# A change to a kernel

A Trainium2 kernel in Tile for eight cores. Each change is traced through the code before it is run; then its result is given, and at the end why.

## The inputs

From the reference program:

~~~python
kernel_name = 'mk_cond_seq_d2_seqx_r4_6b415d'
~~~

The reference program's inputs, by name, type and shape, before any split over the cores:

~~~text
x: bfloat16 [32, 64, 256]
cond_256: bfloat16 [32, 64]
L0_cond_norm_w: bfloat16 [256, 64]
L0_cond_up_w: bfloat16 [2048, 256]
L0_cond_down_w: bfloat16 [256, 1024]
L1_cond_Wd: bfloat16 [128, 256]
L1_cond_bd: bfloat16 [128]
L1_cond_Wu: bfloat16 [256, 128]
L1_cond_bu: bfloat16 [256]
L1_cond_Wdd: bfloat16 [32768, 64]
L1_cond_bdd: bfloat16 [32768]
L1_cond_Wdu: bfloat16 [32768, 64]
L1_cond_bdu: bfloat16 [32768]
~~~

## The kernel

This version passes the check below.

~~~python
from concourse import mybir, bass
from concourse.libnrt import PhysicalAddress, logical_to_physical_core_id
from concourse.kernels.custom_comms.operand import get_peer_info
BF = mybir.dt.bfloat16
F16 = mybir.dt.float16
F32 = mybir.dt.float32
AF = mybir.ActivationFunctionType
ALU = mybir.AluOpType
AX = mybir.AxisListType
CORES = ("core_a", "core_b", "hbm")
def input_shard_spec():
    return {
        "x": (CORES, None, None),
        "L0_cond_up_w": (CORES, None),
        "L0_cond_down_w": (None, CORES),
        "L1_cond_Wdd": (CORES, None),
        "L1_cond_bdd": (CORES,),
        "L1_cond_Wdu": (CORES, None),
        "L1_cond_bdu": (CORES,),
        "L1_cond_Wd": (CORES, None),
        "L1_cond_Wu": (CORES, None),
    }
def kernel(tc, ins, outs):
    nc = tc.nc
    with tc.sbuf_pool(name="sb", bufs=1) as sb, tc.psum_pool(name="ps", bufs=8) as ps:
        with tc.manual_schedule():
            body(tc, nc, ins, outs[0], sb, ps)
def body(tc, nc, ins, out, sb, ps):
    V, S, G, T = nc.vector, nc.scalar, nc.gpsimd, nc.tensor
    groups = [list(range(8))]
    def tile(shape, dt, name):
        return sb.tile(shape, dt, name=name)
    zz = tile([128, 512], BF, "zz")
    def bank(dt=F32, fill=0, n=512):
        b = ps.tile([128, 512], F32, name="bk")
        for _ in range(fill):
            T.matmul(b[:, 0:n], zz[:, 0:128], zz[:, 0:n], start=True, stop=True)
        return b[:] if dt is F32 else b[:].bitcast(dt)
    xn = tile([128, 2, 256], BF, "xn")
    dnat = tile([128, 2, 128], BF, "dnat")
    upn = tile([128, 2, 256], BF, "upn")
    wdn = tile([128, 32, 64], BF, "wdn")
    wun = tile([128, 8, 4, 64], BF, "wun")
    bwd = tile([128, 256], BF, "bwd")
    bwu = tile([128, 128], BF, "bwu")
    bdn = tile([128, 1], BF, "bdn")
    bub = tile([128, 256], BF, "bub")
    cn = tile([32, 64], BF, "cn")
    nwn = tile([128, 2, 64], BF, "nwn")
    ld = nc.sync.dma_start
    ld(out=upn[:], in_=ins["L0_cond_up_w"].rearrange("(k p) d -> p k d", p=128))
    ld(out=xn[:], in_=ins["x"].rearrange("b s d -> (b s) d").rearrange("(t p) d -> p t d", p=128))
    wdl = ins["L1_cond_Wdd"].rearrange("(p t) h -> p t h", p=128)
    ld(out=wdn[:, 0:16], in_=wdl[:, 0:16])
    ld(out=nwn[:], in_=ins["L0_cond_norm_w"].rearrange("(p c) h -> p c h", c=2))
    ld(out=cn[:], in_=ins["cond_256"][:, :])
    ld(out=dnat[:], in_=ins["L0_cond_down_w"].rearrange("(p c) f -> p c f", c=2))
    V.memset(zz[:], 0.0)
    ident = tile([128, 128], BF, "ident")
    G.memset(ident[:], 0.0)
    G.affine_select(out=ident[:], in_=ident[:], pattern=[[-1, 128]], compare_op=ALU.not_equal,
                    fill=1.0, base=0, channel_multiplier=1)
    mhalf = tile([128, 2], F32, "mhalf")
    V.memset(mhalf[:], -0.5)
    gw = tile([128, 1], F32, "gw")
    S.activation(gw[:], mhalf[:, 0:1], AF.Gelu)
    cblk = tile([128, 64], BF, "cblk")
    V.memset(cblk[:], 0.0)
    ones = tile([128, 128], F32, "ones")
    V.memset(ones[:], 1.0)
    mag = tile([128, 2], F32, "mag")
    V.memset(mag[:, 0:1], -1536.0)
    V.memset(mag[:, 1:2], 1536.0)
    identh = tile([128, 128], F16, "identh")
    V.tensor_copy(identh[:], ident[:])
    ident10 = tile([128, 128], BF, "ident10")
    V.tensor_scalar(ident10[:], ident[:], 10.0, None, op0=ALU.mult)
    for pad in (bwd, bwu):
        V.memset(pad[:], 0.0)
    pid = V.partition_id()
    upT = tile([128, 2, 8, 2, 128], BF, "upT")
    rsum_all = tile([128, 8, 1], F32, "rsum_all")
    tT = tile([128, 8, 256], BF, "tT")
    wdT = tile([128, 8, 32, 4], BF, "wdT")
    wuT = tile([128, 8, 32, 4], BF, "wuT")
    every = [tile([128, 8, 256], BF, "every%d" % t) for t in range(2)]
    with tc.collective(replica_groups=groups, sems=8,
                       shared_outs=[upT[:], rsum_all[:], tT[:], wdT[:], wuT[:], every[0][:], every[1][:]]) as cc:
        s_u0, s_u1, s_rs, s_t, s_wd, s_wu, s_o4, s_o5 = cc.sems
        s_o = (s_u0, s_u1, s_rs, s_t, s_o4, s_o5)
        upm = tile([128, 2, 2, 128], BF, "upm")
        def up_send(k):
            sem = (s_u0, s_u1)[k]
            inc = cc.remote_dma_broadcast_einops(
                upT[:, k].rearrange("p r c f -> p r (c f)"), upm[:, k].rearrange("p c f -> p (c f)"),
                remote_sem=sem, repeat="R p f -> S p R f")
            cc.wait_inc(sem, inc, acquire=[upT[:, k]])
        for k in range(2):
            ptu = bank(BF, fill=(9, 0)[k], n=256)
            for c in range(2):
                T.transpose(ptu[:, c * 128:(c + 1) * 128], upn[:, k].rearrange("p (m c) -> p c m", c=2)[:, c], ident[:])
            (V.tensor_copy, S.copy)[k](upm[:, k].rearrange("p c f -> p (c f)"), ptu[:, 0:256])
        up_send(0)
        st = {}
        wdnT = tile([128, 2048], BF, "wdnT")
        def wd_transpose(lo, hi, fill=0, n=512):
            st["wd", lo] = pt1 = bank(BF, fill=fill, n=n)
            for k, j in enumerate(range(lo, hi)):
                T.transpose(pt1[:, k * 128:(k + 1) * 128], wdn[:, 2 * j:2 * j + 2, :].rearrange("p t h -> p (t h)"),
                            ident[:])
        def wd_evac(lo, hi, eng):
            n = hi - lo
            eng(wdnT[:].rearrange("p (q j) -> p q j", j=16)[:, :, lo:hi],
                st["wd", lo][:, 0:n * 128].rearrange("p (j q) -> p q j", j=n))
        ptx = bank(BF)
        for t in range(2):
            for c in range(2):
                T.transpose(ptx[:, (t * 2 + c) * 128:(t * 2 + c + 1) * 128],
                            xn[:, t].rearrange("p (m c) -> p c m", c=2)[:, c], ident[:])
        xTp = tile([128, 2, 2, 128], BF, "xTp")
        V.tensor_copy(xTp[:].rearrange("p t g k -> p (t g k)"), ptx[:, 0:512])
        ms = tile([128, 2], F32, "ms")
        sq = tile([128, 256], BF, "sq")
        for t in range(2):
            S.activation(sq[:], xn[:, t, :], AF.Square, accum_out=ms[:, t:t + 1])
        ptn = bank(BF, fill=1)
        ptc = bank(BF)
        for c in range(2):
            T.transpose(ptn[0:64, c * 128:c * 128 + 128], nwn[:, c, :], ident[:])
        for g in range(2):
            T.transpose(ptc[g * 64:(g + 1) * 64, 0:32], cn[:], ident[0:32, 0:32])
        rsum = tile([128, 1], F32, "rsum")
        V.tensor_reduce(rsum[:], dnat[:], axis=AX.XY, op=ALU.add, apply_absolute_value=True)
        inc = cc.remote_dma_broadcast_einops(rsum_all[:], rsum[:], remote_sem=s_rs, repeat="R p f -> S p R f")
        cc.wait_inc(s_rs, inc, acquire=[rsum_all[:]])
        for g in range(2):
            V.tensor_copy(cblk[g * 64:(g + 1) * 64, g * 32:(g + 1) * 32], ptc[g * 64:(g + 1) * 64, 0:32])
        nwT = tile([64, 256], BF, "nwT")
        S.copy(nwT[:], ptn[0:64, 0:256])
        wd_transpose(0, 4)
        pscale = bank()
        for c in range(2):
            T.matmul(pscale[:, c * 32:c * 32 + 32], nwT[:, c * 128:(c + 1) * 128], cblk[0:64, 0:32],
                     start=True, stop=True)
        wd_transpose(4, 8)
        up_send(1)
        G.memset(wdn[0:1, 16, 0:2], 0.0)
        G.memset(wun[:, 0, 0, 0:2], 0.0)
        ld(out=wdn[:, 16:32], in_=wdl[:, 16:32])
        wuv = ins["L1_cond_Wdu"].rearrange("(dl d4 n ni) h -> d4 n dl (ni h)", d4=4, dl=8, ni=4)
        for d4 in range(4):
            ld(out=wun[d4 * 32:(d4 + 1) * 32].rearrange("p dl ni h -> p dl (ni h)"), in_=wuv[d4])
        ld(out=bwd[0:16, :], in_=ins["L1_cond_Wd"][:, :])
        ld(out=bwd[16:32, :], in_=ins["L1_cond_bdd"].rearrange("(n d) -> n d", d=256))
        ld(out=bwu[0:32, :], in_=ins["L1_cond_Wu"][:, :])
        ld(out=bwu[32:64, :], in_=ins["L1_cond_bdu"].rearrange("(d n) -> d n", n=128))
        ld(out=bub[:], in_=ins["L1_cond_bu"][:].unsqueeze(0).broadcast_to([128, 256]))
        ld(out=bdn[:], in_=ins["L1_cond_bd"][:].unsqueeze(1))
        mse = tile([128, 2], F32, "mse")
        G.tensor_scalar(mse[:], ms[:], 1.0 / 256.0, 1e-6, op0=ALU.mult, op1=ALU.add)
        rs = tile([128, 2], F32, "rs")
        G.tensor_tensor(rs[:], mse[:], mhalf[:], op=ALU.pow)
        h = tile([128, 2, 1024], BF, "h")
        am2 = tile([128, 2, 2], F32, "am2")
        flo = tile([128, 2], F32, "flo")
        G.tensor_tensor(flo[:], mse[:], rs[:], op=ALU.mult)
        G.tensor_scalar(flo[:], flo[:], 1e-5 / 127.0, 0.0, op0=ALU.mult, op1=ALU.add)
        xsT = tile([128, 2, 2, 128], BF, "xsT")
        for t in range(2):
            for c in range(2):
                V.scalar_tensor_tensor(
                    out=xsT[:, t, c].rearrange("p (b s) -> p b s", b=2),
                    in0=pscale[:, bass.ds(pid * 4 + (c * 32 + 2 * t), 2)].unsqueeze(2).broadcast_to([128, 2, 64]),
                    scalar=1.0, in1=xTp[:, t, c].rearrange("p (b s) -> p b s", b=2), op0=ALU.add, op1=ALU.mult)
        xb = tile([128, 2, 256], BF, "xb")
        seld = tile([128, 16], BF, "seld")
        selu = tile([128, 32], BF, "selu")
        bdf = tile([128, 1], F32, "bdf")
        g_ = tile([128, 2, 2, 512], BF, "g_")
        pgs, pvs = {}, {}
        def up_mm(gate, t, k, fill=0):
            p = bank(fill=fill)
            (pgs if gate else pvs)[t, k] = p
            for c in range(2):
                T.matmul(p.rearrange("p (r f) -> p r f", r=4), xsT[:, t, c, :],
                         upT[:, k, gate * 4:gate * 4 + 4, c, :], start=(c == 0), stop=(c == 1))
        def gelu(t, a):
            S.activation(g_[:, t, a, :], pgs[t, a], AF.Gelu, scale=rs[:, t:t + 1])
        def val_copy(t, a):
            v = tile([128, 512], BF, "v%d%d" % (t, a))
            S.copy(v[:], pvs[t, a])
            pvs[t, a] = v[:]
        def mul(t, a, eng=V):
            eng.tensor_tensor(h[:, t, a * 512:(a + 1) * 512], pvs[t, a], g_[:, t, a, :], op=ALU.mult)
        def red(t, a, eng=V):
            eng.tensor_reduce(am2[:, t, a:a + 1], h[:, t, a * 512:(a + 1) * 512], axis=AX.X, op=ALU.max,
                            apply_absolute_value=True)
        wm = tile([128, 1], F32, "wm")
        rsw = tile([128, 2], F32, "rsw")
        tmine = tile([128, 256], BF, "tmine")
        tclip = tile([128, 2, 128], F32, "tclip")
        tern = tile([128, 2, 128], F16, "tern")
        def weight_sum():
            st["rtot"] = rtot = tile([128, 1], F32, "rtot")
            V.tensor_reduce(rtot[:], rsum_all[:], axis=AX.XY, op=ALU.add)
        def weight_mean():
            pm = bank()
            T.matmul(pm[:, 0:1], ones[:], st["rtot"][:], start=True, stop=True)
            V.tensor_scalar(wm[:], pm[:, 0:1], 1.0 / (256.0 * 1024.0), 1e-5, op0=ALU.mult, op1=ALU.max)
            st["ws"] = ws = tile([128, 1], F32, "ws")
            V.reciprocal(ws[:], wm[:])
            G.tensor_scalar(rsw[:], rs[:], wm[:, 0:1], 0.0, op0=ALU.mult, op1=ALU.add)
        def ternary(step):
            if step == 0:
                V.tensor_scalar(tclip[:], dnat[:], st["ws"][:, 0:1], 1.0, op0=ALU.mult, op1=ALU.min)
            else:
                G.tensor_scalar(tern[:], tclip[:], -1.0, 1536.0, op0=ALU.max, op1=ALU.add)
        def tern_transpose():
            ptt = bank(F16)
            for c in range(2):
                T.transpose(ptt[:, c * 128:(c + 1) * 128], tern[:, c, :], identh[:])
            st["ptt"] = ptt
        def tern_evac():
            V.tensor_scalar(tmine[:], st["ptt"][:, 0:256], -1536.0, None, op0=ALU.add)
            inc = cc.remote_dma_broadcast_einops(tT[:], tmine[:], remote_sem=s_t, repeat="R p f -> S p R f")
            cc.wait_inc(s_t, inc, acquire=[tT[:]])
        wunT = tile([128, 16, 32, 4], BF, "wunT")
        wdS = tile([128, 8, 32, 4], BF, "wdS")
        wuS = tile([128, 8, 32, 4], BF, "wuS")
        bduT = tile([128, 32], BF, "bduT")
        def base_mm():
            pb = st["pb"]
            o = pb[:, 0:16].rearrange("p (n g) -> p g n", g=2)
            for g in range(2):
                T.matmul(o[:, g], bwd[:].rearrange("n (m g) -> n g m", g=2)[:, g], seld[:, 8:16], start=True, stop=True)
            T.matmul(pb[:, 16:32], bwu[:], selu[:, 0:16], start=True, stop=True)
            S.copy(bduT[:], pb[:, 0:32])
        def wd_base():
            ph = st["pwd", 0]
            pv = ph.rearrange("p (k g b) -> p g k b", g=2, b=32)
            for g in range(2):
                T.matmul(pv[:, g], bwd[:].rearrange("n (m g) -> n g m", g=2)[:, g],
                         seld[:, 0:8].unsqueeze(2).broadcast_to([128, 8, 32]), start=(g == 0), stop=False)
        def wd_mm(nh):
            if nh:
                st["pwd", 1] = bank()
            ph = st["pwd", nh]
            for k in range(8):
                n = nh * 8 + k
                T.matmul(ph[:, k * 64:(k + 1) * 64], wdnT[:, n * 128:(n + 1) * 128], cblk[:], start=(nh == 1),
                         stop=(nh == 1 or k == 7))
        def wds_evac(nh):
            part = wdS[:, :, nh * 16:(nh + 1) * 16, :]
            ph = st["pwd", nh].rearrange("p (k s b) -> p s k b", s=8, b=4)
            if nh:
                V.tensor_tensor(part, ph, bduT[:, 0:16].unsqueeze(1).unsqueeze(3).broadcast_to([128, 8, 16, 4]),
                                op=ALU.add)
            else:
                S.copy(part, ph)
        def wd_send():
            inc = cc.remote_dma_broadcast_einops(
                wdT[:].rearrange("p r k b -> p r (k b)"), wdS[:].rearrange("p s k b -> p s (k b)"),
                remote_sem=s_wd, rearrange="R P S F -> S P R F")
            cc.wait_inc(s_wd, inc, acquire=[wdT[:]])
        def wu_transpose(dlh):
            st["wu", dlh] = pt1 = bank(BF)
            for g in range(2):
                for ni in range(4):
                    T.transpose(pt1[g * 64:(g + 1) * 64, ni * 128:(ni + 1) * 128], wun[:, 2 * dlh + g, ni, :], ident[:])
        def wunt_evac(dlh):
            S.copy(wunT[:, dlh * 4:dlh * 4 + 4].rearrange("p d n i -> p i d n"),
                st["wu", dlh][:, 0:512].rearrange("p (i d n) -> p i d n", i=4, d=4))
        def wu_base():
            st["pwu", 1] = ph = bank()
            T.matmul(ph.rearrange("p (d b) -> p d b", b=32), bwu[:],
                     selu[:, 16:32].unsqueeze(2).broadcast_to([128, 16, 32]), start=True, stop=False)
        def wu_mm(dh):
            if dh == 0:
                st["pwu", 0] = bank()
            ph = st["pwu", dh].rearrange("p (l g d b) -> p l d g b", l=2, g=2, b=32)
            for k in range(8):
                l, d4 = k // 4, k % 4
                T.matmul(ph[:, l, d4], wunT[:, (dh * 2 + l) * 4 + d4].rearrange("p n i -> p (n i)"), cblk[:],
                         start=(dh == 0), stop=(dh == 0 or k == 7))
        def wu_evac(dh):
            ph = st["pwu", dh].rearrange("p (d s b) -> p s d b", s=8, b=4)
            o = wuS[:, :, dh * 16:(dh + 1) * 16, :]
            if dh:
                S.copy(o, ph)
            else:
                V.tensor_tensor(o, ph, bduT[:, 16:32].unsqueeze(1).unsqueeze(3).broadcast_to([128, 8, 16, 4]), op=ALU.add)
        def wu_send():
            inc = cc.remote_dma_broadcast_einops(
                wuT[:].rearrange("p r d b -> p r (d b)"), wuS[:].rearrange("p s d b -> p s (d b)"),
                remote_sem=s_wu, rearrange="R P S F -> S P R F")
            cc.wait_inc(s_wu, inc, acquire=[wuT[:]])
        wdTv = wdT[:].rearrange("p r (n g) b -> p g b (r n)", g=2)
        wuTv = wuT[:].rearrange("p r d b -> p b (r d)")
        qT = tile([128, 2, 8, 128], BF, "qT")
        def x_bias(t):
            G.tensor_tensor(xb[:, t], xn[:, t], bub[:], op=ALU.add)
        def floor(t):
            pre = tile([128, 1], F32, "pre%d" % t)
            V.scalar_tensor_tensor(out=pre[:], in0=am2[:, t, 0:1], scalar=1.0 / 127.0, in1=flo[:, t:t + 1],
                                   op0=ALU.mult, op1=ALU.max)
            st["pre", t] = pre
        def scales(t):
            amc = tile([128, 1], F32, "amc%d" % t)
            V.tensor_scalar(amc[:], am2[:, t, 1:2], 1.0 / 127.0, st["pre", t][:, 0:1], op0=ALU.mult, op1=ALU.max)
            st["amc", t] = amc
        def recip(t):
            st["qs", t] = qs = tile([128, 1], F32, "qs%d" % t)
            V.reciprocal(qs[:], st["amc", t][:])
        def quant(t, eng=V):
            st["q", t] = q = tile([128, 1024], F16, "q%d" % t)
            eng.tensor_scalar(q[:], h[:, t], st["qs", t][:, 0:1], 1536.0, op0=ALU.mult, op1=ALU.add)
        def q_transpose(t, k):
            st["pq", t, k] = ptq = bank(F16)
            for c in range(4):
                T.transpose(ptq[:, c * 128:(c + 1) * 128],
                            st["q", t][:, k * 512 + c * 128:k * 512 + (c + 1) * 128], identh[:])
        def q_evac(t, k, act=0):
            o = qT[:, t, k * 4:k * 4 + 4].rearrange("p c k -> p (c k)")
            if act:
                S.activation(o, st["pq", t, k][:, 0:512], AF.Identity, bias=mag[:, 0:1])
            else:
                V.tensor_scalar(o, st["pq", t, k][:, 0:512], -1536.0, None, op0=ALU.add)
        def ys_row(t):
            st["ys", t] = ys = tile([128, 1], BF, "ys%d" % t)
            G.tensor_tensor(ys[:], st["amc", t][:], rsw[:, t:t + 1], op=ALU.mult)
        def ys_spread(t):
            pr = bank()
            T.matmul(pr[:, 0:128], st["ys", t][:].broadcast_to([128, 128]), ident[:], start=True, stop=True)
            st["pr", t] = pr
        def ysr(t):
            st["ysr", t] = r = tile([128, 128], F32, "ysr%d" % t)
            S.copy(r[:], st["pr", t][:, 0:128])
        def down(t, g):
            st["py", t, g] = py = bank()
            for c in range(8):
                T.matmul(py[:, 0:128], tT[:, c % 4 * 2 + c // 4, g * 128:(g + 1) * 128], qT[:, t, c, :],
                         start=(c == 0), stop=(c == 7))
        z = tile([128, 2, 128], BF, "z")
        zp = tile([128, 2, 2, 128], BF, "zp")
        dnp = tile([128, 2, 384], BF, "dnp")
        def down_scale(g):
            V.tensor_tensor(z[:, g], st["py", 0, g][:, 0:128], st["ysr", 0][:], op=ALU.mult)
        def down_half(b, g):
            if g == 0:
                st["ph", b] = bank()
            for c in range(8):
                T.matmul(st["ph", b][:, g * 64:(g + 1) * 64], tT[:, c % 4 * 2 + c // 4, g * 128:(g + 1) * 128],
                         qT[:, 1, c, b * 64:(b + 1) * 64], start=(c == 0), stop=(c == 7))
        def half_scale(b):
            V.tensor_tensor(zp[:, b, :, b * 64:(b + 1) * 64], st["ph", b][:, 0:128].rearrange("p (g k) -> p g k", g=2),
                            st["ysr", 1][:, b * 64:(b + 1) * 64].unsqueeze(1).broadcast_to([128, 2, 64]), op=ALU.mult)
        def ad_down(part, gs=(0, 1)):
            if part == 0:
                st["pd"] = bank()
            pd, r = st["pd"], (xTp[:, 0] if part == 0 else z)
            for g in gs:
                for b in range(2):
                    T.matmul(pd[:, b * 64:(b + 1) * 64], wdTv[:, g, b, :], r[:, g, b * 64:(b + 1) * 64],
                             start=(part == 0 and b == 0 and g == 0), stop=(part == 1 and b == 1 and g == 1))
        def half_down(b, part):
            if part == 0:
                st["pd", b] = bank()
            r = xTp[:, 1] if part == 0 else zp[:, b]
            for g in range(2):
                T.matmul(st["pd", b][:, 0:64], wdTv[:, g, 2 + b, :], r[:, g, b * 64:(b + 1) * 64],
                         start=(part == 0 and g == 0), stop=(part == 1 and g == 1))
        def ad_relu():
            S.activation(dnp[:, 0].rearrange("p (b k) -> p b k", b=2)[:, :, 0:64],
                         st["pd"][:, 0:128].rearrange("p (b k) -> p b k", b=2), AF.Relu, bias=bdf[:, 0:1], scale=0.1)
        def half_relu(b):
            S.activation(dnp[:, 1, b * 192:b * 192 + 64], st["pd", b][:, 0:64], AF.Relu, bias=bdf[:, 0:1], scale=0.1)
        def residual(key, y):
            st["pu", key] = pu = bank()
            puv = pu[:, 0:256].rearrange("p (m g) -> p g m", g=2)
            for g in range(2):
                T.matmul(puv[:, g], y[:, g], ident10[:], start=(g == 0), stop=False)
        def ad_up(key, t, bs):
            for b in bs:
                T.matmul(st["pu", key][:, 0:256], dnp[:, t, b * 128:(b + 1) * 128], wuTv[:, 2 * t + b, :],
                         start=False, stop=(b == bs[-1]))
        def out_sum(key, t, lo, hi):
            V.scalar_tensor_tensor(out=every[t][lo:hi, 0], in0=st["pu", key][lo:hi, 0:256], scalar=0.1,
                                   in1=xb[lo:hi, t, :], op0=ALU.mult, op1=ALU.add)
        ov = out.rearrange("b s d -> (b s) d").rearrange("(r t p) d -> t p r d", p=128, t=2)
        def send():
            for arm in tc.SwitchCoreId([mybir.EngineType.Pool, mybir.EngineType.SP, mybir.EngineType.Activation], n=128):
                base = arm.logical - arm.logical % 8
                cores = [PhysicalAddress.from_phys(logical_to_physical_core_id(base + r, arm.node_id_4),
                                                   node_id=arm.node_id_4) for r in range(8)]
                rank = arm.logical - base
                if rank:
                    to = get_peer_info(arm.pa, cores[0])
                    far = rank // 6
                    for t, lo, hi, k in ((0, 0, 128, 5 if rank == 1 else far), (1, 0, 64, 4 if far else 2), (1, 64, 128, 4 if far else 3)):
                        cc.remote_dma(every[t][lo:hi, rank], every[t][lo:hi, 0], remote_sem=s_o[k], pid=to.peer_pid,
                                      routing_id=to.peer_routing_id, dma_engine_mask=to.peer_dma_mask)
                    continue
                count = [get_peer_info(c, cores[0]).peer_dma_mask.bit_count() for c in cores[1:]]
                for t, lo, hi, k, a, e in ((0, 0, 128, 5, 0, 2), (0, 0, 128, 0, 2, 6), (0, 0, 128, 1, 6, 8), (1, 0, 64, 2, 0, 6),
                                           (1, 64, 128, 3, 0, 6), (1, 0, 128, 4, 6, 8)):
                    inc = sum(count[max(a - 1, 0):e - 1])
                    cc.wait_inc(s_o[k], 2 * inc if k == 4 else inc, acquire=[every[t][lo:hi, max(a, 1):e]])
                    nc.sync.dma_start(out=ov[t][lo:hi, a:e], in_=every[t][lo:hi, a:e])
        G.tensor_tensor(seld[:], ident10[:, 0:16], ident[:, 16:32], op=ALU.add)
        G.tensor_tensor(selu[:], ident10[:, 0:32], ident[:, 32:64], op=ALU.add)
        G.memset(dnp[:], 0.0)
        G.memset(zp[:], 0.0)
        wd_evac(0, 4, S.copy)
        weight_sum()
        wd_evac(4, 8, V.tensor_copy)
        up_mm(1, 0, 0)
        gelu(0, 0)
        up_mm(0, 0, 0)
        weight_mean()
        up_mm(1, 1, 0)
        gelu(1, 0)
        mul(0, 0)
        ternary(0)
        red(0, 0)
        up_mm(1, 0, 1)
        gelu(0, 1)
        up_mm(0, 0, 1)
        mul(0, 1)
        ternary(1)
        red(0, 1)
        up_mm(0, 1, 0)
        val_copy(1, 0)
        mul(1, 0, G)
        up_mm(1, 1, 1)
        gelu(1, 1)
        wd_transpose(8, 16)
        wd_evac(8, 16, S.copy)
        tern_transpose()
        up_mm(0, 1, 1)
        floor(0)
        tern_evac()
        scales(0)
        recip(0)
        quant(0, G)
        mul(1, 1)
        red(1, 0)
        red(1, 1)
        wu_transpose(0)
        wu_transpose(1)
        st["pwd", 0] = bank()
        st["pb"] = bank()
        wu_transpose(2)
        wu_transpose(3)
        wunt_evac(0)
        wunt_evac(1)
        wunt_evac(2)
        wd_base()
        base_mm()
        wd_mm(0)
        wds_evac(0)
        ys_row(0)
        q_transpose(0, 0)
        q_transpose(0, 1)
        wd_mm(1)
        ys_spread(0)
        floor(1)
        scales(1)
        q_evac(0, 0)
        q_evac(0, 1, 1)
        recip(1)
        quant(1, G)
        wunt_evac(3)
        wds_evac(1)
        wd_send()
        ys_row(1)
        G.tensor_copy(bdf[:], bdn[:])
        x_bias(0)
        x_bias(1)
        ysr(0)
        wu_base()
        wu_mm(0)
        down(0, 0)
        wu_mm(1)
        wu_evac(0)
        wu_evac(1)
        wu_send()
        down_scale(0)
        down(0, 1)
        down_scale(1)
        q_transpose(1, 0)
        q_transpose(1, 1)
        q_evac(1, 0, 1)
        q_evac(1, 1)
        ys_spread(1)
        ysr(1)
        ad_down(0)
        ad_down(1)
        ad_relu()
        residual("a", z)
        down_half(0, 0)
        down_half(0, 1)
        half_scale(0)
        ad_up("a", 0, (0, 1))
        for sent in (tmine[0:1, 0:2], wdS[0:1, 0, 0, 0:2], wuS[0:1, 0, 0, 0:2], upm[0:1, 1, 0, 0:2]):
            G.memset(sent, 0.0)
        out_sum("a", 0, 0, 128)
        down_half(1, 0)
        half_down(0, 0)
        half_down(0, 1)
        half_relu(0)
        down_half(1, 1)
        half_scale(1)
        half_down(1, 0)
        residual("b", zp[:, 0])
        ad_up("b", 1, (0,))
        out_sum("b", 1, 0, 64)
        half_down(1, 1)
        half_relu(1)
        residual("c", zp[:, 1])
        ad_up("c", 1, (1,))
        out_sum("c", 1, 64, 128)
        send()
~~~

## The check

Each version is built for the chip and then run in the instruction-level simulator with its race detector on. The run must end, and the outputs must be finite and agree with the reference within bounds. A version can fail by a data race, a semaphore race, a deadlock, NaN or inf, wrong values, a read of memory that it has not written, or a refusal by the build. The simulator fills memory that was never written with NaN and refuses most reads of bytes that still belong to an earlier tile. Tile gives a tile its slot at its first write; tiles of one tag take their slots in the order in which the code first writes them, while other ready work may be reordered; a deadlock over slots is found when the kernel is built.

## Change 1, to the kernel above

~~~diff
--- before.py
+++ after.py
@@ -264,9 +264,8 @@
             cc.wait_inc(s_wd, inc, acquire=[wdT[:]])
         def wu_transpose(dlh):
             st["wu", dlh] = pt1 = bank(BF)
-            for g in range(2):
-                for ni in range(4):
-                    T.transpose(pt1[g * 64:(g + 1) * 64, ni * 128:(ni + 1) * 128], wun[:, 2 * dlh + g, ni, :], ident[:])
+            for ni in range(4):
+                T.transpose(pt1[:, ni * 128:(ni + 1) * 128], wun[:, 2 * dlh:2 * dlh + 2, ni, :], ident[:])
         def wunt_evac(dlh):
             S.copy(wunT[:, dlh * 4:dlh * 4 + 4].rearrange("p d n i -> p i d n"),
                 st["wu", dlh][:, 0:512].rearrange("p (i d n) -> p i d n", i=4, d=4))
~~~

### Trace

1. The diff has one hunk, in `wu_transpose(dlh)`. The loops over `g` (2) and `ni` (4), eight transposes, become one loop over `ni`, four transposes. Output changes from `pt1[g*64:(g+1)*64, ...]` to `pt1[:, ...]`. Input changes from `wun[:, 2*dlh+g, ni, :]`, shape [128, 64], to `wun[:, 2*dlh:2*dlh+2, ni, :]`, shape [128, 2, 64]. Buffers touched: `wun`, `ident`, one "bk" bank. No semaphore, tag or tile size is altered.

2. Do the values land in the same places? Old, `dlh=0`, `ni=0`: g=0 puts `wun[p, 0, 0, h]` at partition h, column p; g=1 puts `wun[p, 1, 0, h]` at partition 64+h, column p. New: the free index of the input is m = g*64 + h, so partition m, column p receives `wun[p, g, 0, h]`. Middle trip `dlh=2`, `ni=1`: slices 4 and 5 to columns 128..255. Last trip `dlh=3`, `ni=3`: slices 6 and 7 to columns 384..511. The slice end is 8, equal to the dim of `wun`. The mapping is identical.

3. Are the sizes legal? Contraction is 128 partitions, stationary columns 2*64 = 128, moving operand `ident` 128 columns. Output is 128 x 128 bf16, 256 bytes per partition, and the four fill bytes 0..1023 of the 2 KiB bank. The output dtype is bf16 through the bitcast, matching the input, as a transpose needs. Pairs are aligned: each run starts at an even slot and has 128 elements.

4. Does the input pattern still describe the data? `wun` is [128, 8, 4, 64], so a `dl` step is 256 elements and h steps by 1. The pattern is partition, [256, 2], [1, 64]. The two free dims do not merge into one step, because 64 differs from 256. Both dims step inside one partition's row of 2048 elements, and the largest offset is 7*256 + 3*64 + 63 = 2047. The Trainium skill's SBUF page gives each operand one start address and up to four step/count pairs, with partitions from dim 0 alone; this fits.

5. Could the builder demand a two-dimensional stationary operand? Other calls pass flattened ones: `wdn[...].rearrange("p t h -> p (t h)")` and `wunT[...].rearrange("p n i -> p (n i)")`, while multi-dim patterns appear on moving operands and outputs, as in `wd_base`. A shape comparison inside `transpose`, [128, 128] against the reverse of [128, 2, 64], would refuse this one. The printed lines do not contain that check. The TensorE page describes DoubleRow weights with a 3D pattern, so the weight load is not limited to one free dim in hardware. Fast Weight Load reads four chunks of 32 columns; these would start at 0, 32, 256 and 288, not evenly spaced, and how the back end treats that is not printed. This risk stays open.

6. Who wrote the bytes? `G.memset(wun[:, 0, 0, 0:2], 0.0)` and then four loads, `d4` 0 to 3, each 32 partitions over all `dl`, `ni`, h. All 128 partitions of every slice are covered before any read. A new transpose reads two slices from the same loads, so Tile's tracked dependency on all four DMAs covers it.

7. Is accumulation state disturbed? Each transpose overwrites and never accumulates, so one clearing the bank's bits leaves the preceding 128 columns' data intact. Old quadrants 0-1 and 2-3 were written separately; now all four at once. The bank holds nothing else, and no open group shares it: `st["pwd", 0]` and `st["pb"]` are separate tiles.

8. Bank slots: `bank(BF)` is still called once per `wu_transpose`, first write still in the same order, so the "bk" tiles take their slots in the same order as before. `wunt_evac(dlh)` reads `[:, 0:512]` on all 128 partitions, all written by four instructions. The reader waits on the last transpose; matmuls complete in program order by the TensorE page, so all four are done.

9. Timing: four fewer PE instructions per call, sixteen in total. No hand-made wait counts PE instructions; collective increments count DMAs only, so no threshold moves.

10. Weighing: values, coverage, banks and semaphores all agree. The riskiest new access is the stationary `wun[:, 2*dlh:2*dlh+2, ni, :]` with two unmergeable free dims; `wuv` loads cover its bytes and the operand encoding permits its form. The forecast is a pass, with a build refusal over operand shape as the remaining danger.

Verdict before the run: it passes the check (chance of passing: 66 in 100).

### Result

The version was refused by the build.

~~~text
AssertionError: matmul: the stationary operand (lhsT) lowers to [[2048, 128], [256, 2], [1, 64]], which must be a [K, M] pattern with exactly one free dimension (got 3 dims including the partition dim); slice or rearrange lhsT so its free dims merge (the compiler back end: "RHS AP can only have one free dimension")
~~~

## Trying a fix

Step 5 left this refusal open. In the message, [2048, 128] is the partition dim, [256, 2] the two `dl` slices and [1, 64] `h`; step 4 already shows that 256 against 64 cannot merge. A repair must make slices `dl` and `dl+1` adjacent, so `wun` has to be loaded with `ni` outside `dl`.

~~~diff
--- before.py
+++ after.py
@@ -41,5 +41,5 @@
     upn = tile([128, 2, 256], BF, "upn")
     wdn = tile([128, 32, 64], BF, "wdn")
-    wun = tile([128, 8, 4, 64], BF, "wun")
+    wun = tile([128, 4, 8, 64], BF, "wun")
     bwd = tile([128, 256], BF, "bwd")
     bwu = tile([128, 128], BF, "bwu")
@@ -148,7 +148,7 @@
         G.memset(wun[:, 0, 0, 0:2], 0.0)
         ld(out=wdn[:, 16:32], in_=wdl[:, 16:32])
-        wuv = ins["L1_cond_Wdu"].rearrange("(dl d4 n ni) h -> d4 n dl (ni h)", d4=4, dl=8, ni=4)
-        for d4 in range(4):
-            ld(out=wun[d4 * 32:(d4 + 1) * 32].rearrange("p dl ni h -> p dl (ni h)"), in_=wuv[d4])
+        wuv = ins["L1_cond_Wdu"].rearrange("(dl p ni) h -> ni p dl h", p=128, dl=8, ni=4)
+        for ni in range(4):
+            ld(out=wun[:, ni], in_=wuv[ni])
         ld(out=bwd[0:16, :], in_=ins["L1_cond_Wd"][:, :])
         ld(out=bwd[16:32, :], in_=ins["L1_cond_bdd"].rearrange("(n d) -> n d", d=256))
@@ -266,5 +266,6 @@
             st["wu", dlh] = pt1 = bank(BF)
             for ni in range(4):
-                T.transpose(pt1[:, ni * 128:(ni + 1) * 128], wun[:, 2 * dlh:2 * dlh + 2, ni, :], ident[:])
+                T.transpose(pt1[:, ni * 128:(ni + 1) * 128],
+                            wun[:, ni, 2 * dlh:2 * dlh + 2, :].rearrange("p g h -> p (g h)"), ident[:])
         def wunt_evac(dlh):
             S.copy(wunT[:, dlh * 4:dlh * 4 + 4].rearrange("p d n i -> p i d n"),
~~~

With `dl` step 64, two slices form one run of 128 elements, so the stationary operand has one free dimension. The old partition `d4 * 32 + n` is the new `p`, since `d4` steps 128 rows and `n` steps 4. Four loads of [128, 8, 64] still fill the same tile size. The memset now overlaps only the `ni` 0 load; the others follow it on the same queue. The new DRAM pattern is the remaining, small risk. Chance of passing: 88 in 100.

The patched version passed the check.

The pass confirms that the merged operand builds and that the new load puts the right values in place. The patch cures the fault for the check and keeps all four transposes per call; it was not run on a chip. It gives up contiguous runs of 256 elements in the loads' source, now 64. The statement before the patch that `wun` "has to be loaded with `ni` outside `dl`" is too strong: an on-chip copy could reorder `wun` too.

## Why change 1 failed

The rule comes from the message: the stationary operand, here the data operand of `T.transpose`, must be a `[K, M]` pattern with exactly one free dimension. Two free dims that both have a count above 1, as here, merge only when the outer step equals the inner step times the inner count. Before the change, the integer index `2 * dlh + g` dropped the `dl` dim, so only the contiguous `h` was left.

On a chip. The build refuses this version, so no program exists and nothing reaches a chip.

The trace in hindsight. Step 5 went wrong. It asked the right question, whether the builder wants a stationary operand with one free dim, and step 4 had already found that the two dims do not merge. It left the doubt open, but discounted it with a hardware argument, DoubleRow's 3D pattern, and step 10 added that the operand encoding permits the form and still forecast a pass. DoubleRow is an explicit `perf_mode` that this transpose does not set, so it says nothing about a plain one. Step 4's "this fits" holds only against the general operand layout: the stationary operand has the narrower rule that the message states, and step 10 relied on that general layout.

The printed code pointed to the refusal. The stationary operands keep one mergeable free dim, for instance `wdn[:, 2 * j:2 * j + 2, :]`, whose steps 64 and 1 over 64 merge, or `upn[:, k].rearrange("p (m c) -> p c m", c=2)[:, c]`, one free dim of step 2. Several free dims appear on moving operands and outputs, as in `wd_base`.

Step 3's "stationary columns 2*64 = 128" is right as a count but leaves out their layout. The patched version keeps the output mapping of step 2 and the bank use of step 8, and its pass bears both out for the check. Step 6's coverage by `d4` loads does not carry over: there the four `ni` loads fill `wun`.

To carry over. When transposes or matmuls are merged by widening a slice of the stationary operand, compute its free steps and counts, and check that they collapse into one free dimension. A matching element count, or a legal general access pattern, does not show this. If they do not collapse, see whether the tile can be laid out so that they do.
